# A change to a kernel

A Trainium2 kernel in raw Bass. Each change is traced through the code before it is run; then its result is given, and at the end why.

## The inputs

The reference program's inputs, by name, type and shape:

~~~text
L0_attn_a_x: float32 [4, 2048, 256]
L0_attn_a_W: float32 [256, 256]
L0_attn_a_b: float32 [256]
L0_attn_b_Wq: float32 [1024, 256]
L0_attn_b_bq: float32 [1024]
L0_attn_b_Wk: float32 [1024, 256]
L0_attn_b_bk: float32 [1024]
L0_attn_b_Wv: float32 [1024, 256]
L0_attn_b_bv: float32 [1024]
L0_attn_b_Wo: float32 [256, 1024]
L0_attn_b_bo: float32 [256]
L0_ffn_W_r: float32 [256, 256]
L0_ffn_W_k: float32 [256, 256]
L0_ffn_W_v: float32 [256, 256]
L0_ffn_mu_r: float32 [256]
L0_ffn_mu_k: float32 [256]
~~~

## The kernel

This version passes the check below. Parts that the changes do not touch are left out, as marked.

~~~python
from contextlib import ExitStack
import concourse.bass as bass
import numpy as np
from concourse import mybir
F32 = mybir.dt.float32
F32R = mybir.dt.float32r
F16 = mybir.dt.float16
BF16 = mybir.dt.bfloat16
U32 = mybir.dt.uint32
ALU = mybir.AluOpType
ACT = mybir.ActivationFunctionType
AX = mybir.AxisListType
P = 128
BATCH, SEQ, C = 4, 2048, 256
NBLK = BATCH * SEQ // P
BPB = SEQ // P
CK = C // P
EPS = 1e-5
HEADS, HD = 16, 64
QKV = HEADS * HD
GROUP = 4
NG = HEADS // GROUP
SCALE = 1.0 / float(np.sqrt(HD))
MASKED = -1e30
W_TOP = 2.0**4
O_TOP = 2.0**10
S_LEAST = 2.0**-16
O_LEAST = 2.0**-40
BIAS_SHARE = 2.0**-8
EXPONENT = 0x7F800000
class Need:
    def __init__(self, eng):
        self.eng = eng
    def __call__(self, sem, count):
        if not isinstance(count, int) or count > 0:
            self.eng.wait_ge(sem, count)
def identity(nc, pool, tile, made, n=1):
    nc.gpsimd.memset(tile[:, :], 0.0).then_inc(made, 1)
    pool.wait_ge(made, n)
    nc.gpsimd.affine_select(out=tile[:, :], in_=tile[:, :], compare_op=ALU.not_equal, fill=1.0,
                            base=0, pattern=[[-1, P]], channel_multiplier=1).then_inc(made, 1)
def ffn_constants(nc, stack):
    def sb(what, shape, dt=F32):
        return stack.enter_context(nc.sbuf_tensor(f"ffn_{what}", shape, dt))
    return (sb("w_h", [P, 2, CK, C], F32R), sb("w_l", [P, 2, CK, C], F32R), sb("w_v", [P, CK, C]),
            sb("mu", [P, 2, CK]), sb("mu_rest", [P, 2, CK]), sb("ident", [P, P]))
def ffn_phase(nc, sems, name, x_in, x_out, tiles, weights=None, value=None, side=None):
    CB = 4
    N = CB * P
    CHUNKS = NBLK // CB
    CPB = CHUNKS // BATCH
    SLOTS = 6
    AHEAD = 4
    R, K = 0, 1
    HIGH, LOW = 0, 1
    TERMS = ((HIGH, HIGH), (LOW, HIGH), (HIGH, LOW))
    RUN = range(-AHEAD, CHUNKS + 3)
    BEHIND_NTH = {(R, 1): 0, (K, 1): 1, (R, 0): 2, (K, 0): 3}
    BEHIND_LAST = (3, 1)
    MIX_NTH = {(K, 1): 0, (K, 0): 1, (R, 0): 2, (R, 1): 3}
    MIX_LAST = {K: 1, R: 3}
    MIXED_LAST = (2, 3)
    MATRIX_NTH = {K: 0, R: 1}
    def sem(what):
        return sems.enter_context(nc.semaphore(f"{name}_{what}"))
    def done(c, nth=0, of=1):
        return of * c + nth + 1
    def last_first(c, h):
        return done(c, 1 - h, 2)
    def in_turn(c, h):
        return done(c, h, 2)
    def real(c):
        return 0 <= c < CHUNKS
    with ExitStack() as mem:
        def sb(what, shape, dt=F32):
            return mem.enter_context(nc.sbuf_tensor(f"{name}_{what}", shape, dt))
        def bank(what):
            return mem.enter_context(nc.psum_tensor(f"{name}_{what}", [P, 2, 512], F32))
        x = sb("x", [P, SLOTS, CB, C])
        xn = sb("xn", [P, 2, CB, C])
        stats = sb("stats", [P, 2, CB, 6])
        mv = sb("mv", [P, 2, CB, 2])
        veps = sb("veps", [P, 2, CB])
        rstd = sb("rstd", [P, 2, CB])
        shift = sb("shift", [P, 2, CB])
        power = sb("power", [P, CB])
        eps = sb("eps", [P, CB])
        zero = sb("zero", [P, 2, CK, 1])
        behind = sb("behind", [P, 2, CK, 2 * N + 1])
        mix = sb("mix", [P, 2, CK, N])
# ... lines 91 to 96 left out
        w_h, w_l, w_v, mu, mu_rest, ident = tiles
        WR, WK = range(2)
        t_ps = bank("t_ps")
        k_ps = bank("k_ps")
        r_ps = bank("r_ps")
        v_ps = bank("v_ps")
# ... lines 103 to 119 left out
        low_made = sem("low_made")
        k_done = sem("k_done")
        relu_made = sem("relu_made")
        act_made = sem("act_made")
        r_done = sem("r_done")
        gate_made = sem("gate_made")
        v_done = sem("v_done")
        gated_made = sem("gated_made")
        x_made = sem("x_made")
        READY = 3 if weights is None else 5
        if weights is not None:
            w_raw = sb("w_raw", [P, 2, CK, C])
            consts = sem("consts")
            rest_made = sem("rest_made")
        if value is not None:
            value_wt, value_b = value
            wa = sb("wa", [P, CK, C])
            ba = sb("ba", [P, C])
            vb = sb("vb", [P, BATCH, C])
            value_in = sem("value_in")
            wa_in = sem("wa_in")
            va_stats = sem("va_stats")
            va_mv = sem("va_mv")
            va_veps = sem("va_veps")
            va_rstd = sem("va_rstd")
            va_xn = sem("va_xn")
            va_t = sem("va_t")
            va_xt = sem("va_xt")
            va_done = sem("va_done")
            vb_made = sem("vb_made")
        def loads(c):
            return 32 * (c // SLOTS) + 16
        def stores(c):
            return 32 * (c // SLOTS) + 32
        def chunk(ap, c):
            return ap[:, c * CB:(c + 1) * CB, :]
        def halved(tile, c, h):
            return tile[:, c % SLOTS, 2 * h:2 * h + 2, :].rearrange("p a c -> p (a c)")
        block = mem.enter_context(nc.Block())
        @block.sync
        def _(sp):
            need = Need(sp)
            if value is not None:
                sp.dma_start(xn[:, 0, :, :], x_in[1, 0:NBLK:BPB, :].partition_broadcast(P)).then_inc(value_in, 16)
            def fetch(c):
                if real(c):
                    need(moved[c % SLOTS], stores(c - SLOTS))
                    sp.dma_start(x[:, c % SLOTS, :, :], chunk(x_in, c)).then_inc(moved[c % SLOTS], 16)
            def store(c):
                if real(c):
                    sp.wait_ge(x_made, in_turn(c, 1))
                    sp.dma_start(chunk(x_out, c), x[:, c % SLOTS, :, :]).then_inc(moved[c % SLOTS], 16)
            for c in RUN:
                store(c - 1)
                fetch(c + AHEAD)
                if side is not None:
                    side.sync(sp, c)
            for c in range(CHUNKS - SLOTS, CHUNKS):
                sp.wait_ge(moved[c % SLOTS], stores(c))
        @block.gpsimd
        def _(pool):
            need = Need(pool)
            nc.gpsimd.memset(power[:, :], -0.5).then_inc(ready, 1)
            nc.gpsimd.memset(eps[:, :], EPS).then_inc(ready, 1)
            nc.gpsimd.memset(zero[:, :, :, :], 0.0).then_inc(ready, 1)
            if weights is not None:
                identity(nc, pool, ident, ready, 4)
            pool.wait_ge(ready, 3)
            if value is not None:
                pool.wait_ge(va_mv, 1)
                nc.gpsimd.tensor_tensor(veps[:, 1, :], mv[:, 1, :, 1], eps[:, :], ALU.add).then_inc(va_veps, 1)
                pool.wait_ge(va_veps, 1)
                nc.gpsimd.tensor_tensor(rstd[:, 1, :], veps[:, 1, :], power[:, :], ALU.pow).then_inc(va_rstd, 1)
            def std_of(c):
                if real(c):
                    pool.wait_ge(mv_made, c + 1)
                    need(xn_made, 2 * (c - 1))
                    nc.gpsimd.tensor_tensor(veps[:, c % 2, :], mv[:, c % 2, :, 1], eps[:, :],
                                            ALU.add).then_inc(veps_made, 1)
                    pool.wait_ge(veps_made, c + 1)
                    nc.gpsimd.tensor_tensor(rstd[:, c % 2, :], veps[:, c % 2, :], power[:, :],
                                            ALU.pow).then_inc(rstd_made, 1)
            def add_gated(c, h):
                if real(c):
                    pool.wait_ge(gated_made, in_turn(c, h))
                    nc.gpsimd.tensor_tensor(halved(x, c, h), halved(x, c, h), gated[:, c % 2, h, :],
                                            ALU.add).then_inc(x_made, 1)
            for c in RUN:
                add_gated(c - 2, 1)
                std_of(c + 2)
                add_gated(c - 1, 0)
        @block.vector
        def _(dve):
            need = Need(dve)
            if value is not None:
                dve.wait_ge(value_in, 16)
                for j in range(CB):
                    last = nc.vector.bn_stats(stats[:, 1, j, :], xn[:, 0, j, :])
                last.then_inc(va_stats, 1)
                dve.wait_ge(va_stats, 1)
                for j in range(CB):
                    last = nc.vector.bn_aggr(mv[:, 1, j, :], stats[:, 1, j, :])
                last.then_inc(va_mv, 1)
                dve.wait_ge(va_rstd, 1)
                for j in range(CB):
                    last = nc.vector.tensor_scalar(xn[:, 0, j, :], xn[:, 0, j, :], mv[:, 1, j, 0:1],
                                                   rstd[:, 1, j:j + 1], ALU.subtract, ALU.mult)
                last.then_inc(va_xn, 1)
            if weights is not None:
                dve.wait_ge(consts, 16 * 4)
                nc.vector.tensor_scalar(mu_rest[:, :, :], mu[:, :, :], -1.0, 1.0, ALU.mult, ALU.add).then_inc(rest_made, 1)
                dve.wait_ge(w_high, 1)
                nc.vector.tensor_tensor(w_l[:, :, :, :], w_raw[:, :, :, :], w_h[:, :, :, :].bitcast(F32),
                                        ALU.subtract).then_inc(w_low, 1)
            if value is not None:
                for b in range(BATCH):
                    dve.wait_ge(va_done, b + 1)
                    nc.vector.tensor_tensor(vb[:, b, :], (k_ps, v_ps)[b // 2][:, b % 2, 0:C],
                                            ba[:, :], ALU.add).then_inc(vb_made, 1)
            def take(c):
                if value is not None and real(c):
                    dve.wait_ge(moved[c % SLOTS], loads(c))
                    dve.wait_ge(vb_made, c // CPB + 1)
                    row = vb[:, c // CPB, :].unsqueeze(1).broadcast_to([P, CB, C])
                    nc.vector.tensor_tensor(x[:, c % SLOTS, :, :], x[:, c % SLOTS, :, :], row,
                                            ALU.add).then_inc(valued, 1)
            def moments(c):
                if real(c):
                    if value is not None:
                        dve.wait_ge(valued, c + 1)
                    else:
                        dve.wait_ge(moved[c % SLOTS], loads(c))
                    need(shift_made, c - 1)
                    for j in range(CB):
                        last = nc.vector.bn_stats(stats[:, c % 2, j, :], x[:, c % SLOTS, j, :])
                    last.then_inc(stats_made, 1)
# ... lines 256 to 260 left out
            def shift_of(c):
                if real(c):
                    dve.wait_ge(rstd_made, c + 1)
                    need(xn_made, 2 * (c - 1))
                    nc.vector.scalar_tensor_tensor(shift[:, c % 2, :], mv[:, c % 2, :, 0], -1.0, rstd[:, c % 2, :],
                                                   ALU.mult, ALU.mult).then_inc(shift_made, 1)
            def mixed(c, m, k):
                if real(c):
                    dve.wait_ge(behind_made, done(c, BEHIND_LAST[k], 4))
                    dve.wait_ge(edge_made, c // 2 + 1)
                    need(high_made, done(c - 1, MATRIX_NTH[m], 2))
                    need(low_made, done(c - 1, MATRIX_NTH[m], 2))
                    at = c % 2 * N
                    nc.vector.scalar_tensor_tensor(mix[:, m, k, :], t_ps[:, k, :], mu[:, m, k:k + 1],
                                                   behind[:, m, k, at:at + N], ALU.mult,
                                                   ALU.add).then_inc(mix_made, 1)
            def low_of(c, m):
                if real(c):
                    dve.wait_ge(high_made, done(c, MATRIX_NTH[m], 2))
                    need((r_done, k_done)[m], done(c - 2, 1, 2))
                    nc.vector.tensor_tensor(mix_l[:, c % 2, m, :, :], mix[:, m, :, :],
                                            mix_h[:, c % 2, m, :, :].bitcast(F32),
                                            ALU.subtract).then_inc(low_made, 1)
            def gate_value(c, h):
                if real(c):
                    dve.wait_ge(gate_made, last_first(c, h))
                    dve.wait_ge(v_done, in_turn(c, h))
                    need(x_made, in_turn(c - 2, h))
                    nc.vector.tensor_tensor(gated[:, c % 2, h, :], v_ps[:, h, :], gate[:, c % 2, h, :],
                                            ALU.mult).then_inc(gated_made, 1)
            for c in RUN:
                low_of(c, K)
                gate_value(c - 2, 1)
                moments(c + 2)
                low_of(c, R)
                mixed(c + 1, K, 1)
                gate_value(c - 1, 0)
                shift_of(c + 2)
                take(c + 3)
                mixed(c + 1, K, 0)
                mixed(c + 1, R, 0)
                mixed(c + 1, R, 1)
                if side is not None:
                    side.vector(dve, c)
        @block.scalar
        def _(act_e):
            need = Need(act_e)
            if value is not None:
                act_e.dma_start(wa[:, :, :], value_wt.rearrange("(k p) c -> p k c", p=P)).then_inc(wa_in, 16)
                act_e.dma_start(ba[:, :], value_b.partition_broadcast(P)).then_inc(wa_in, 16)
            if weights is not None:
                wr_t, wk_t, wv_t, mu_r, mu_k = weights
                for w, ap in ((WR, wr_t), (WK, wk_t)):
                    act_e.dma_start(w_raw[:, w, :, :], ap.rearrange("(k p) c -> p k c", p=P)).then_inc(consts, 16)
                act_e.dma_start(mu[:, R, :], mu_r).then_inc(consts, 16)
                act_e.dma_start(mu[:, K, :], mu_k).then_inc(consts, 16)
                act_e.dma_start(w_v[:, :, :], wv_t.rearrange("(k p) c -> p k c", p=P)).then_inc(wv_in, 16)
                act_e.wait_ge(consts, 16 * 4)
                nc.scalar.activation(w_h[:, :, :, :], w_raw[:, :, :, :], ACT.Copy).then_inc(w_high, 1)
            if value is not None:
                act_e.wait_ge(va_t, BATCH)
                for b in range(BATCH):
                    nc.scalar.activation(mix[:, b // 2, :, (b % 2) * P:(b % 2 + 1) * P],
                                         t_ps[:, :, b * P:(b + 1) * P], ACT.Copy).then_inc(va_xt, 1)
            if weights is not None:
                act_e.wait_ge(rest_made, 1)
            def edge(c):
                if real(c) and c % 2 == 0:
                    need(mix_made, done(c - 2, 3, 4))
                    if c % CPB == 0:
                        act_e.wait_ge(ready, 3)
                        nc.scalar.activation(behind[:, :, :, 0:1], zero[:, :, :, :], ACT.Copy).then_inc(edge_made, 1)
                    else:
                        act_e.wait_ge(behind_made, done(c - 1, 3, 4))
                        nc.scalar.activation(behind[:, :, :, 0:1], behind[:, :, :, 2 * N:2 * N + 1],
                                             ACT.Copy).then_inc(edge_made, 1)
            def behind_of(c, m, k):
                if real(c):
                    act_e.wait_ge(t_done, last_first(c, k))
                    need(mix_made, done(c - 2, MIX_NTH[m, k], 4))
                    if c % 2 == 1:
                        act_e.wait_ge(edge_made, c // 2 + 1)
                    at = c % 2 * N + 1
                    nc.scalar.activation(behind[:, m, k, at:at + N], t_ps[:, k, :], ACT.Copy,
                                         scale=mu_rest[:, m, k:k + 1]).then_inc(behind_made, 1)
            def high_of(c, m):
                if real(c):
                    act_e.wait_ge(mix_made, done(c, MIX_LAST[m], 4))
                    need((r_done, k_done)[m], done(c - 2, 1, 2))
                    nc.scalar.activation(mix_h[:, c % 2, m, :, :], mix[:, m, :, :], ACT.Copy).then_inc(high_made, 1)
            def normalize(c, part):
                if real(c):
                    act_e.wait_ge(shift_made, c + 1)
                    need(t_done, last_first(c - 2, 0))
                    if value is not None and c == 0:
                        act_e.wait_ge(va_t, BATCH)
                    for j in (2 * part, 2 * part + 1):
                        last = nc.scalar.activation(xn[:, c % 2, j, :], x[:, c % SLOTS, j, :], ACT.Identity,
                                                    bias=shift[:, c % 2, j:j + 1], scale=rstd[:, c % 2, j:j + 1])
                    last.then_inc(xn_made, 1)
            def relu_of(c, m):
                if real(c):
                    act_e.wait_ge(k_done, done(c, m, 2))
                    need(act_made, in_turn(c - 1, m))
                    nc.scalar.activation(relu[:, m, :], k_ps[:, m, :], ACT.Relu).then_inc(relu_made, 1)
            def square_of(c, m):
                if real(c):
                    act_e.wait_ge(relu_made, done(c, m, 2))
                    need(v_done, in_turn(c - 2, 1))
                    nc.scalar.activation(act[:, c % 2, m, :], relu[:, m, :], ACT.Square).then_inc(act_made, 1)
            def sigmoid_of(c, h):
                if real(c):
                    act_e.wait_ge(r_done, last_first(c, h))
                    need(gated_made, in_turn(c - 2, h))
                    nc.scalar.activation(gate[:, c % 2, h, :], r_ps[:, h, :], ACT.Sigmoid).then_inc(gate_made, 1)
            for c in RUN:
                normalize(c + 2, 0)
# ... lines 378 to 389 left out
                square_of(c + 1, 0)
                square_of(c + 1, 1)
                if side is not None:
                    side.scalar(act_e, c)
        @block.tensor
        def _(pe):
            need = Need(pe)
            w_parts = (w_h, w_l)
            if weights is not None:
                pe.wait_ge(ready, READY)
            if value is not None:
                pe.wait_ge(va_xn, 1)
                for b in range(BATCH):
                    for k in range(CK):
                        last = nc.tensor.transpose(t_ps[:, k, b * P:(b + 1) * P],
                                                   xn[:, 0, b, k * P:(k + 1) * P], ident[:, :])
                    last.then_inc(va_t, 1)
                pe.wait_ge(va_xt, BATCH)
                pe.wait_ge(wa_in, 32)
                for b in range(BATCH):
                    for k in range(CK):
                        last = nc.tensor.matmul((k_ps, v_ps)[b // 2][:, b % 2, 0:C],
                                                mix[:, b // 2, k, (b % 2) * P:(b % 2 + 1) * P], wa[:, k, :],
                                                start=k == 0, stop=k == CK - 1)
                    last.then_inc(va_done, 1)
            def transposes(c, k):
                if real(c):
                    pe.wait_ge(xn_made, 2 * (c + 1))
                    need(mix_made, done(c - 1, MIXED_LAST[k], 4))
                    for j in range(CB):
                        last = nc.tensor.transpose(t_ps[:, k, j * P:(j + 1) * P],
                                                   xn[:, c % 2, j, k * P:(k + 1) * P], ident[:, :])
                    last.then_inc(t_done, 1)
            def keys_of(c, m):
                if real(c):
                    pe.wait_ge(low_made, done(c, MATRIX_NTH[K], 2))
                    need(relu_made, done(c - 1, m, 2))
                    if weights is not None and c == 0:
                        pe.wait_ge(w_low, 1)
                        pe.wait_ge(vb_made, BATCH)
                    for n, (wp, xp) in enumerate(TERMS):
                        for k in range(CK):
# ... lines 432 to 470 left out
class Prepared:
    QN, KN, VN, ON = range(4)
    def __init__(self, nc, sems, held, wq_t, wk_t, wv_t, wo_t, bq, bk):
        def sb(what, shape, dt=F32):
            return held.enter_context(nc.sbuf_tensor(f"pre_{what}", shape, dt))
        def sem(what):
            return sems.enter_context(nc.semaphore(f"pre_{what}"))
# ... lines 478 to 491 left out
        self.w_up = sb("w_up", [P, 4])
        self.s_scale = sb("s_scale", [P, 1])
        self.o_down = sb("o_down", [P, 1])
        self.spill = nc.dram_tensor("w_max_of_partitions", (P, 4), F32, kind="Internal").ap()
        self.raw_in = sem("raw_in")
        self.w_maxed = sem("w_maxed")
        self.spilled = sem("spilled")
        self.all_in = sem("all_in")
        self.chain = sem("chain")
        self.w_upped = sem("w_upped")
        self.w_high = sem("w_high")
        self.w_low = sem("w_low")
    SPILL_AT, SCALE_AT = 3, 5
    CAST_AT = (6, 8, 10, 12)
    def sync(self, sp, c):
        if c == 0:
            for n, ap in enumerate(self.sources):
                sp.dma_start(self.raw[:, n, :].rearrange("p (k c) -> p k c", k=ap.shape[0] // P),
                             ap.rearrange("(k p) c -> p k c", p=P)).then_inc(self.raw_in, 16)
            for n, ap in enumerate(self.bias_sources):
                sp.dma_start(self.bias[:, n, :], ap).then_inc(self.raw_in, 16)
        if c == self.SPILL_AT:
            sp.wait_ge(self.w_maxed, 1)
            sp.dma_start(self.spill, self.w_max[:, :]).then_inc(self.spilled, 16)
        if c == self.SPILL_AT + 1:
            sp.wait_ge(self.spilled, 16)
            sp.dma_start(self.w_all[:, :], self.spill.rearrange("p n -> (p n)").partition_broadcast(P))\
                .then_inc(self.all_in, 16)
    def target(self, n):
        if n == self.ON:
            return (self.wo_h[:, :, :].rearrange("p a c -> p (a c)"), self.wo_l[:, :, :].rearrange("p a c -> p (a c)"),
                    self.raw[:, n, :])
        cols = slice(n * QKV, (n + 1) * QKV)
        return (self.w_h[:, :, cols], self.w_l[:, :, cols], self.raw[:, n, :].rearrange("p (k c) -> p k c", k=CK))
    def vector(self, dve, c):
        nc = self.nc
        if c in (1, 2):
            dve.wait_ge(self.raw_in, 16 * 6)
            for n in (2 * c - 2, 2 * c - 1):
                nc.vector.tensor_reduce(self.w_max[:, n:n + 1], self.raw[:, n, :], AX.X, ALU.max,
                                        apply_absolute_value=True)
        if c == 2:
            nc.vector.tensor_reduce(self.b_max[:, :], self.bias[:, :, :], AX.X, ALU.max,
                                    apply_absolute_value=True).then_inc(self.chain, 1)
            dve.wait_ge(self.chain, 1)
            nc.vector.scalar_tensor_tensor(self.w_max[:, 0:2], self.b_max[:, :], BIAS_SHARE, self.w_max[:, 0:2],
                                           ALU.mult, ALU.max).then_inc(self.w_maxed, 1)
        if c == self.SCALE_AT:
            w_pow, w_up = self.w_pow, self.w_up
            dve.wait_ge(self.all_in, 16)
            nc.vector.tensor_reduce(self.w_top[:, :], self.w_all[:, :].rearrange("p (q n) -> p n q", n=4), AX.X,
                                    ALU.max).then_inc(self.chain, 1)
            dve.wait_ge(self.chain, 2)
            nc.vector.tensor_scalar(w_pow[:, :].bitcast(U32), self.w_top[:, :].bitcast(U32), EXPONENT, None,
                                    ALU.bitwise_and).then_inc(self.chain, 1)
            dve.wait_ge(self.chain, 3)
            nc.vector.tensor_scalar(w_pow[:, 0:2], w_pow[:, 0:2], S_LEAST, 1.0 / W_TOP, ALU.max, ALU.mult)
            nc.vector.tensor_scalar(w_pow[:, 2:3], w_pow[:, 2:3], O_LEAST, 1.0 / W_TOP, ALU.max, ALU.mult)
            nc.vector.tensor_scalar(w_pow[:, 3:4], w_pow[:, 3:4], O_LEAST, 1.0 / O_TOP, ALU.max,
                                    ALU.mult).then_inc(self.chain, 1)
            dve.wait_ge(self.chain, 4)
            nc.vector.reciprocal(w_up[:, :], w_pow[:, :]).then_inc(self.w_upped, 1)
            dve.wait_ge(self.w_upped, 1)
            nc.vector.tensor_scalar(self.bias[:, 0, :], self.bias[:, 0, :], w_up[:, 0:1], None, ALU.mult)
            nc.vector.tensor_scalar(self.bias[:, 1, :], self.bias[:, 1, :], w_up[:, 1:2], None, ALU.mult)
            nc.vector.scalar_tensor_tensor(self.s_scale[:, :], w_pow[:, 0:1], -SCALE, w_pow[:, 1:2], ALU.mult, ALU.mult)
            nc.vector.tensor_tensor(self.o_down[:, :], w_pow[:, 2:3], w_pow[:, 3:4], ALU.mult)
        if c - 1 in self.CAST_AT:
            n = self.CAST_AT.index(c - 1)
            high, low, raw = self.target(n)
            dve.wait_ge(self.w_high, n + 1)
            nc.vector.scalar_tensor_tensor(low, raw, w_up_of(self, n), high, ALU.mult,
                                           ALU.subtract).then_inc(self.w_low, 1)
    def scalar(self, act, c):
        if c in self.CAST_AT:
            n = self.CAST_AT.index(c)
            high, low, raw = self.target(n)
            act.wait_ge(self.w_upped, 1)
            self.nc.scalar.activation(high, raw, ACT.Copy, scale=w_up_of(self, n)).then_inc(self.w_high, 1)
def w_up_of(prepared, n):
    return prepared.w_up[:, n:n + 1]
def attention_phase(nc, sems, x_in, x_out, pre, bv, bo, cos, sin):
    SB = 4
    NS = NBLK // SB
    SPB = SEQ // (SB * P)
    STEPS = NS * NG
    WCOLS = QKV // P
    VE = HD + 1
    HI, LO = 0, 1
    TERMS = ((HI, HI), (HI, LO), (LO, HI))
    QC, KC, VC = 0, QKV, 2 * QKV
    SLOTS = NG + 2 * SB
    HB = 4
    def sem(what):
        return sems.enter_context(nc.semaphore(f"at_{what}"))
    with ExitStack() as mem:
        def sb(what, shape, dt=F32):
            return mem.enter_context(nc.sbuf_tensor(f"at_{what}", shape, dt))
        def pb(what, shape):
            return mem.enter_context(nc.psum_tensor(f"at_{what}", shape, F32))
# ... lines 592 to 603 left out
        stats = sb("stats", [P, SB, 6])
        mv = sb("mv", [P, SB, 2])
        veps = sb("veps", [P, SB])
        rstd = sb("rstd", [P, SB])
        shift = sb("shift", [P, SB])
        power = sb("power", [P, SB])
        eps = sb("eps", [P, SB])
# ... lines 611 to 678 left out
        MADE = 10
        OUT_BIAS_MADE = 11
        block = mem.enter_context(nc.Block())
        STEPS_RUN = range(-2 * NG, STEPS + 6)
        def step(t):
            return 0 <= t < STEPS
        def big(S):
            return 0 <= S < NS
        def turned(n):
            return 16 * (n // 2 + 1)
        def xt_ready(S):
            return 16 * (S // 2 + 1)
        def tab_ready(S):
            return 32 * (S // 2 + 1)
        def own(t, b):
            return NG + SB * (t % 2) + b
        @block.sync
        def _(sp):
            need = Need(sp)
            sp.dma_start(bv_cols[:, :], bv).then_inc(const_in, 16)
            sp.dma_start(out_bias[:, :], bo.partition_broadcast(P)).then_inc(const_in, 16)
            def turn_p(t, b):
                if step(t):
                    n = 4 * t + b
                    sp.wait_ge(p_low, n + 1)
                    need(pv_done, n - 1)
                    sp.dma_start(pt[:, n % 2, :, :, :, :].rearrange("p e h s t -> p (e h s) t"),
                                 halves[:, n % HB, :, :, :].rearrange("p e h k -> p (e h k)"),
                                 transpose=True).then_inc(pt_in[n % 2], 16)
            def turn_context(t):
                if step(t):
                    sp.wait_ge(ct_low, t + 1)
                    need(o_done, SB * (t // NG - 1))
                    sp.dma_start(ct[:, t // NG % 2, t % NG, :, :, :, :].rearrange("p e b a t -> p (e b a) t"),
                                 c_halves[:, :, :, :].rearrange("p e b c -> p (e b c)"),
                                 transpose=True).then_inc(ct_in, 16)
            def turn_x(S):
                if big(S):
                    sp.wait_ge(x_low, S + 1)
                    need(v_done[1], NG * (S - 1))
                    sp.dma_start(xt[:, S % 2, :, :, :, :].rearrange("p e b k t -> p (e b k) t"),
                                 x_halves[:, :, :, :].rearrange("p e b c -> p (e b c)"),
                                 transpose=True).then_inc(xt_in[S % 2], 16)
            def load_x(S):
                if big(S):
                    need(x_low, S)
                    sp.dma_start(x_ln[:, :, :], x_in[:, SB * S:SB * (S + 1), :]).then_inc(ln_in, 16)
            def load_tables(S):
                if big(S):
                    for n in range(4):
                        need(q_made[n], NG * (S - 1))
                        need(k_made[n], NG * (S - 1))
                    at = SB * P * (S % SPB)
                    for e, table in enumerate((cos, sin)):
                        sp.dma_start(tables[:, S % 2, e, :], table[:, at:at + SB * P]).then_inc(tab_in[S % 2], 16)
            def load_residual(i):
                if step(i):
                    need(stored[i % 2], 16 * (i // 2))
                    sp.dma_start(x_res[:, i % 2, :], x_in[:, i, :]).then_inc(res_in[i % 2], 16)
            def store(i):
                if step(i):
                    sp.wait_ge(x_made, i + 1)
                    sp.dma_start(x_out[:, i, :], x_res[:, i % 2, :]).then_inc(stored[i % 2], 16)
# ... lines 742 to 757 left out
            for r in range(2):
                sp.wait_ge(stored[r], 16 * NBLK // 2)
        @block.gpsimd
        def _(pool):
            need = Need(pool)
            nc.gpsimd.memset(power[:, :], -0.5)
            nc.gpsimd.memset(eps[:, :], EPS).then_inc(made, 1)
            nc.gpsimd.memset(masks[:, :, :], 0.0).then_inc(made, 1)
            nc.gpsimd.memset(rows[:, :], 0.0).then_inc(made, 1)
            pool.wait_ge(made, 3)
            nc.gpsimd.memset(masks[:, 0, 0:P], MASKED).then_inc(made, 1)
            past = dict(compare_op=ALU.is_ge, fill=MASKED, base=0, pattern=[[1, P]], channel_multiplier=-1)
            until = dict(compare_op=ALU.is_ge, fill=MASKED, base=0, pattern=[[-1, P]], channel_multiplier=1)
            for kind, half, rule in ((0, 1, until), (1, 0, past), (1, 1, until)):
                part = masks[:, kind, half * P:(half + 1) * P]
                nc.gpsimd.affine_select(out=part, in_=part, **rule).then_inc(made, 1)
            nc.gpsimd.memset(kt[:, :, 0:NG, :], 0.0).then_inc(made, 1)
            nc.gpsimd.memset(v_h[:, 0:NG, :, 0:HD], 0.0)
            nc.gpsimd.memset(v_h[:, :, :, HD:VE], 1.0).then_inc(made, 1)
            nc.gpsimd.memset(v_l[:, 0:NG, :, :], 0.0).then_inc(made, 1)
            def key_product(t, n):
                if step(t):
                    r = t // NG % 2
                    pool.wait_ge(tab_in[r], tab_ready(t // NG))
                    pool.wait_ge(k_copied, t + 1)
                    need(k_roped[n // 2], t)
                    nc.gpsimd.tensor_tensor(k_by[:, n, :], k_first[:, :], tables[:, r, n // 3, :],
                                            ALU.mult).then_inc(k_made[n], 1)
            def query_product(t, n):
                if step(t):
                    r = t // NG % 2
                    pool.wait_ge(tab_in[r], tab_ready(t // NG))
                    pool.wait_ge(q_copied, t + 1)
                    need(q_roped[n // 2], t)
                    nc.gpsimd.tensor_tensor(q_by[:, n, :], q_first[:, :], tables[:, r, n // 3, :],
                                            ALU.mult).then_inc(q_made[n], 1)
            def key(t, half):
                if step(t):
                    pool.wait_ge(k_made[2 * half], t + 1)
                    pool.wait_ge(k_made[2 * half + 1], t + 1)
                    need(s_done, 2 * t - 2)
                    need(k_carried, t - 1)
                    nc.gpsimd.tensor_tensor(kt[:, half, own(t, 0):own(t, 0) + SB, :].rearrange("p s t -> p (s t)"),
                                            k_by[:, 2 * half, :], k_by[:, 2 * half + 1, :],
                                            (ALU.subtract, ALU.add)[half]).then_inc(k_roped[half], 1)
            def query(t, half):
                if step(t):
                    pool.wait_ge(q_made[2 * half], t + 1)
                    pool.wait_ge(q_made[2 * half + 1], t + 1)
                    need(s_done, 2 * t - 2)
                    nc.gpsimd.tensor_tensor(qt[:, t % 2, half, :], q_by[:, 2 * half, :], q_by[:, 2 * half + 1, :],
                                            (ALU.subtract, ALU.add)[half]).then_inc(q_roped[half], 1)
            def inverse_std(S):
                if big(S):
                    pool.wait_ge(mv_made, 2 * (S + 1))
                    need(xn_made, S)
                    nc.gpsimd.tensor_tensor(veps[:, :], mv[:, :, 1], eps[:, :], ALU.add).then_inc(veps_made, 1)
                    pool.wait_ge(veps_made, S + 1)
                    nc.gpsimd.tensor_tensor(rstd[:, :], veps[:, :], power[:, :], ALU.pow).then_inc(rstd_made, 1)
            def after_p_low(t, b):
                if step(t):
                    pool.wait_ge(p_low, 4 * t + b + 1)
            def context_low(t):
                if step(t):
                    pool.wait_ge(ct_high, t + 1)
                    nc.gpsimd.tensor_tensor(c_halves[:, 1, :, :], ctx[:, t % 2, :, :], c_halves[:, 0, :, :],
                                            ALU.subtract).then_inc(ct_low, 1)
            for t in STEPS_RUN:
                S, g = divmod(t, NG)
# ... lines 827 to 841 left out
        def _(dve):
# ... lines 843 to 846 left out
            dve.wait_ge(ob_done, 1)
            nc.vector.tensor_tensor(out_bias[:, :], c_ps[:, 0:C], out_bias[:, :], ALU.add).then_inc(out_bias_made, 1)
            dve.wait_ge(out_bias_made, 1)
            nc.vector.tensor_scalar(out_bias[:, :], out_bias[:, :], pre.w_up[:, 2:3], pre.w_up[:, 3:4], ALU.mult,
                                    ALU.mult).then_inc(out_bias_made, 1)
            dve.wait_ge(out_bias_made, 2)
            nc.vector.tensor_copy(bias_parts[:, :], out_bias[:, :]).then_inc(out_bias_made, 1)
            dve.wait_ge(out_bias_made, 3)
            nc.vector.tensor_tensor(out_bias[:, :], out_bias[:, :], bias_parts[:, :],
                                    ALU.subtract).then_inc(out_bias_made, 1)
            dve.wait_ge(out_bias_made, 4)
            nc.vector.tensor_copy(bias_parts[32:64, :], out_bias[32:64, :]).then_inc(out_bias_made, 1)
            nc.vector.tensor_copy(bias_parts[64:P, :], out_bias[64:P, :]).then_inc(out_bias_made, 1)
            dve.wait_ge(out_bias_made, 6)
            nc.vector.tensor_tensor(out_bias[64:P, :], out_bias[64:P, :], bias_parts[64:P, :],
                                    ALU.subtract).then_inc(out_bias_made, 1)
            dve.wait_ge(out_bias_made, 7)
            nc.vector.tensor_copy(bias_parts[64:P, :], out_bias[64:P, :]).then_inc(out_bias_made, 1)
# ... lines 865 to 879 left out
            def p_low_of(t, b):
                if step(t):
                    n = 4 * t + b
                    dve.wait_ge(p_high, n + 1)
                    nc.vector.tensor_tensor(halves[:, n % HB, 1, :, :], prob[:, n % 2, :, :], halves[:, n % HB, 0, :, :],
                                            ALU.subtract).then_inc(p_low, 1)
            def context(t, b):
                if step(t):
# ... lines 888 to 893 left out
                    nc.vector.tensor_tensor(ctx[:, t % 2, b, :].rearrange("p (h d) -> p h d", d=HD),
                                            src[:, :, 0:HD], inv[:, :, :].broadcast_to([P, GROUP, HD]),
                                            ALU.mult).then_inc(ctx_made, 1)
            def moments(S, part):
                if big(S):
# ... lines 899 to 907 left out
            def shift_of(S):
                if big(S):
                    dve.wait_ge(rstd_made, S + 1)
                    need(xn_made, S)
                    nc.vector.scalar_tensor_tensor(shift[:, :], mv[:, :, 0], -1.0, rstd[:, :], ALU.mult,
                                                   ALU.mult).then_inc(shift_made, 1)
            def x_low_of(S):
                if big(S):
                    dve.wait_ge(x_high, S + 1)
                    nc.vector.tensor_tensor(x_halves[:, 1, :, :], x_ln[:, :, :], x_halves[:, 0, :, :],
                                            ALU.subtract).then_inc(x_low, 1)
            def residual(i):
                if step(i):
                    dve.wait_ge(o_done, i + 1)
                    dve.wait_ge(res_in[i % 2], 16 * (i // 2 + 1))
                    nc.vector.scalar_tensor_tensor(x_res[:, i % 2, :], o_ps[:, 0:C], pre.o_down[:, :],
                                                   x_res[:, i % 2, :], ALU.mult, ALU.add).then_inc(x_made, 1)
            def v_low_of(t, half):
                if step(t):
                    dve.wait_ge(v_high[half], t + 1)
                    at = own(t, 2 * half)
                    nc.vector.tensor_tensor(v_l[:, at:at + 2, :, :],
                                            pr_ps[:, half, :].rearrange("p (b h d) -> p b h d", b=2, d=HD),
                                            v_h[:, at:at + 2, :, 0:HD], ALU.subtract).then_inc(v_low[half], 1)
            def key_product(t, n):
                if step(t):
                    r, g = t // NG % 2, t % NG
                    dve.wait_ge(tab_in[r], tab_ready(t // NG))
                    dve.wait_ge(k_done[1], t + 1)
                    need(k_roped[n // 2], t)
                    nc.vector.scalar_tensor_tensor(k_by[:, n, :], pr_ps[:, 1, :], bias[:, 1, 2 * g + 1:2 * g + 2],
                                                   tables[:, r, n % 2, :], ALU.add, ALU.mult).then_inc(k_made[n], 1)
            def query_product(t, n):
                if step(t):
                    r, g = t // NG % 2, t % NG
                    dve.wait_ge(tab_in[r], tab_ready(t // NG))
                    dve.wait_ge(q_done[1], t + 1)
                    need(q_roped[n // 2], t)
                    nc.vector.scalar_tensor_tensor(q_by[:, n, :], pr_ps[:, 1, :], bias[:, 0, 2 * g + 1:2 * g + 2],
                                                   tables[:, r, n % 2, :], ALU.add, ALU.mult).then_inc(q_made[n], 1)
            for t in STEPS_RUN:
                S, g = divmod(t, NG)
# ... lines 950 to 977 left out
        def _(act):
            need = Need(act)
            def exponentials(t, b):
                if step(t):
                    n = 4 * t + b
                    act.wait_ge(top_made, n + 1)
                    for h in range(GROUP):
                        last = nc.scalar.activation(prob[:, n % 2, h, :], prob[:, n % 2, h, :], ACT.Exp,
                                                    bias=top[:, n % 2, h:h + 1], scale=-1.0)
                    last.then_inc(p_made, 1)
            def p_high_of(t, b):
                if step(t):
                    n = 4 * t + b
                    act.wait_ge(p_made, n + 1)
                    need(pt_in[n % 2], turned(n - HB))
                    nc.scalar.activation(halves[:, n % HB, 0, :, :], prob[:, n % 2, :, :], ACT.Copy)\
                        .then_inc(p_high, 1)
            def v_high_of(t, half):
                if step(t):
# ... lines 997 to 1000 left out
                    nc.scalar.activation(v_h[:, at:at + 2, :, 0:HD],
                                         pr_ps[:, half, :].rearrange("p (b h d) -> p b h d", b=2, d=HD),
                                         ACT.Copy).then_inc(v_high[half], 1)
            def carry_keys(t):
                if step(t):
                    act.wait_ge(k_roped[0], t + 1)
                    act.wait_ge(k_roped[1], t + 1)
                    act.wait_ge(s_done, 2 * t + 1)
                    nc.scalar.activation(kt[:, :, t % NG, :], kt[:, :, own(t, SB - 1), :], ACT.Copy)\
                        .then_inc(k_carried, 1)
            def carry_values(t):
                if step(t):
                    act.wait_ge(v_low[1], t + 1)
                    act.wait_ge(pv_done, 4 * t + 1)
                    nc.scalar.activation(v_h[:, t % NG, :, :], v_h[:, own(t, SB - 1), :, :], ACT.Copy)
                    nc.scalar.activation(v_l[:, t % NG, :, :], v_l[:, own(t, SB - 1), :, :], ACT.Copy)\
                        .then_inc(v_carried, 1)
            def context_high(t):
                if step(t):
                    act.wait_ge(ctx_made, 4 * t + 4)
                    need(ct_in, 16 * t)
                    nc.scalar.activation(c_halves[:, 0, :, :], ctx[:, t % 2, :, :], ACT.Copy).then_inc(ct_high, 1)
            def key_copy(t):
                if step(t):
                    g = t % NG
                    act.wait_ge(k_done[0], t + 1)
                    need(k_made[0], t)
                    need(k_made[3], t)
                    nc.scalar.activation(k_first[:, :], pr_ps[:, 0, :], ACT.Identity,
                                         bias=bias[:, 1, 2 * g:2 * g + 1]).then_inc(k_copied, 1)
# ... lines 1031 to 1038 left out
            def normalize(S):
                if big(S):
                    act.wait_ge(shift_made, S + 1)
                    for blk in range(SB):
                        last = nc.scalar.activation(x_ln[:, blk, :], x_ln[:, blk, :], ACT.Identity,
                                                    bias=shift[:, blk:blk + 1], scale=rstd[:, blk:blk + 1])
                    last.then_inc(xn_made, 1)
            def x_high_of(S):
                if big(S):
                    act.wait_ge(xn_made, S + 1)
                    need(xt_in[(S - 1) % 2], xt_ready(S - 1))
                    nc.scalar.activation(x_halves[:, 0, :, :], x_ln[:, :, :], ACT.Copy).then_inc(x_high, 1)
            for t in STEPS_RUN:
                S, g = divmod(t, NG)
# ... lines 1053 to 1105 left out
            def keys_of(t, half):
                if step(t):
                    r = t // NG % 2
                    pe.wait_ge(xt_in[r], xt_ready(t // NG))
                    need(v_low[half], t)
                    project(r, KC + t % NG * 2 * P, half, k_done[half])
# ... lines 1112 to 1185 left out
def build(nc, x, wa_t, ba, wq_t, bq, wk_t, bk, wv_t, bv, wo_t, bo, wr_t, wkk_t, wvv_t, mu_r, mu_k, cos, sin, out):
    x1 = nc.dram_tensor("x_after_ffn", (P, NBLK, C), F32, kind="Internal").ap()
    x2 = nc.dram_tensor("x_after_attention", (P, NBLK, C), F32, kind="Internal").ap()
# ... lines 1189 to 1196 left out
def rope_tables():
    freq = (1.0 / np.power(np.float32(10000.0), np.arange(0, HD, 2, dtype=np.float32) / np.float32(HD))).astype(np.float32)
    angle = np.arange(SEQ, dtype=np.float32)[:, None] * freq[None, :]
    lay = lambda a: np.ascontiguousarray(np.tile(a.astype(np.float32).T, (GROUP, 1)))
    return lay(np.cos(angle)), lay(np.sin(angle))
def by_halves(w):
    return w.reshape((NG, GROUP, 2, HD // 2) + w.shape[1:]).swapaxes(1, 2).reshape(w.shape)
def kernel(**inputs):
# ... lines 1205 to 1223 left out
    args = [nc.dram_tensor(f"in_{n}", v.shape, _mybir.dt.from_np(v.dtype), kind="ExternalInput").ap()
            for n, v in arrays.items()]
    out = nc.dram_tensor("out_x", (P, NBLK, C), _mybir.dt.float32, kind="ExternalOutput").ap()
# ... lines 1227 to 1231 left out
~~~

## The check

Each version is built for the chip and then run in the instruction-level simulator with its race detector on. The run must end, and the outputs must be finite and agree with the reference within bounds. A version can fail by a data race, a semaphore race, a deadlock, NaN or inf, wrong values, a read of memory that it has not written, or a refusal by the build. The simulator fills memory that was never written with NaN and refuses most reads of bytes that still belong to an earlier tile.

## Change 1, to the kernel above

~~~diff
--- before.py
+++ after.py
@@ -129,13 +129,18 @@
         READY = 3 if weights is None else 5
         if weights is not None:
             w_raw = sb("w_raw", [P, 2, CK, C])
-            consts = sem("consts")
+            w_in = sem("w_in")
+            mu_in = sem("mu_in")
             rest_made = sem("rest_made")
         if value is not None:
             value_wt, value_b = value
             wa = sb("wa", [P, CK, C])
             ba = sb("ba", [P, C])
             vb = sb("vb", [P, BATCH, C])
+            va = sb("va", [BATCH, C])
+            va_moments = sb("va_moments", [BATCH, 6])
+            va_mean = sb("va_mean", [BATCH, 2])
+            va_stds = sb("va_stds", [BATCH, 2])
             value_in = sem("value_in")
             wa_in = sem("wa_in")
             va_stats = sem("va_stats")
@@ -160,7 +165,7 @@
         def _(sp):
             need = Need(sp)
             if value is not None:
-                sp.dma_start(xn[:, 0, :, :], x_in[1, 0:NBLK:BPB, :].partition_broadcast(P)).then_inc(value_in, 16)
+                sp.dma_start(va[:, :], x_in[1, 0:NBLK:BPB, :]).then_inc(value_in, 16)
             def fetch(c):
                 if real(c):
                     need(moved[c % SLOTS], stores(c - SLOTS))
@@ -187,9 +192,10 @@
             pool.wait_ge(ready, 3)
             if value is not None:
                 pool.wait_ge(va_mv, 1)
-                nc.gpsimd.tensor_tensor(veps[:, 1, :], mv[:, 1, :, 1], eps[:, :], ALU.add).then_inc(va_veps, 1)
+                nc.gpsimd.tensor_tensor(va_stds[:, 0:1], va_mean[:, 1:2], eps[0:BATCH, 0:1], ALU.add).then_inc(va_veps, 1)
                 pool.wait_ge(va_veps, 1)
-                nc.gpsimd.tensor_tensor(rstd[:, 1, :], veps[:, 1, :], power[:, :], ALU.pow).then_inc(va_rstd, 1)
+                nc.gpsimd.tensor_tensor(va_stds[:, 1:2], va_stds[:, 0:1], power[0:BATCH, 0:1],
+                                        ALU.pow).then_inc(va_rstd, 1)
             def std_of(c):
                 if real(c):
                     pool.wait_ge(mv_made, c + 1)
@@ -213,29 +219,24 @@
             need = Need(dve)
             if value is not None:
                 dve.wait_ge(value_in, 16)
-                for j in range(CB):
-                    last = nc.vector.bn_stats(stats[:, 1, j, :], xn[:, 0, j, :])
-                last.then_inc(va_stats, 1)
+                nc.vector.bn_stats(va_moments[:, :], va[:, :]).then_inc(va_stats, 1)
                 dve.wait_ge(va_stats, 1)
-                for j in range(CB):
-                    last = nc.vector.bn_aggr(mv[:, 1, j, :], stats[:, 1, j, :])
-                last.then_inc(va_mv, 1)
+                nc.vector.bn_aggr(va_mean[:, :], va_moments[:, :]).then_inc(va_mv, 1)
                 dve.wait_ge(va_rstd, 1)
-                for j in range(CB):
-                    last = nc.vector.tensor_scalar(xn[:, 0, j, :], xn[:, 0, j, :], mv[:, 1, j, 0:1],
-                                                   rstd[:, 1, j:j + 1], ALU.subtract, ALU.mult)
-                last.then_inc(va_xn, 1)
+                nc.vector.tensor_scalar(va[:, :], va[:, :], va_mean[:, 0:1], va_stds[:, 1:2], ALU.subtract,
+                                        ALU.mult).then_inc(va_xn, 1)
+            def value_of(b):
+                dve.wait_ge(va_done, b + 1)
+                nc.vector.tensor_tensor(vb[:, b, :], v_ps[:, b // 2, b % 2 * C:(b % 2 + 1) * C], ba[:, :],
+                                        ALU.add).then_inc(vb_made, 1)
             if weights is not None:
-                dve.wait_ge(consts, 16 * 4)
+                dve.wait_ge(mu_in, 32)
                 nc.vector.tensor_scalar(mu_rest[:, :, :], mu[:, :, :], -1.0, 1.0, ALU.mult, ALU.add).then_inc(rest_made, 1)
                 dve.wait_ge(w_high, 1)
                 nc.vector.tensor_tensor(w_l[:, :, :, :], w_raw[:, :, :, :], w_h[:, :, :, :].bitcast(F32),
                                         ALU.subtract).then_inc(w_low, 1)
             if value is not None:
-                for b in range(BATCH):
-                    dve.wait_ge(va_done, b + 1)
-                    nc.vector.tensor_tensor(vb[:, b, :], (k_ps, v_ps)[b // 2][:, b % 2, 0:C],
-                                            ba[:, :], ALU.add).then_inc(vb_made, 1)
+                value_of(0)
             def take(c):
                 if value is not None and real(c):
                     dve.wait_ge(moved[c % SLOTS], loads(c))
@@ -300,6 +301,9 @@
                 mixed(c + 1, K, 0)
                 mixed(c + 1, R, 0)
                 mixed(c + 1, R, 1)
+                if value is not None and c == -2:
+                    for b in range(1, BATCH):
+                        value_of(b)
                 if side is not None:
                     side.vector(dve, c)
         @block.scalar
@@ -307,21 +311,24 @@
             need = Need(act_e)
             if value is not None:
                 act_e.dma_start(wa[:, :, :], value_wt.rearrange("(k p) c -> p k c", p=P)).then_inc(wa_in, 16)
+            if weights is not None:
+                wr_t, wk_t, wv_t, mu_r, mu_k = weights
+                act_e.dma_start(mu[:, R, :], mu_r).then_inc(mu_in, 16)
+                act_e.dma_start(mu[:, K, :], mu_k).then_inc(mu_in, 16)
+            if value is not None:
                 act_e.dma_start(ba[:, :], value_b.partition_broadcast(P)).then_inc(wa_in, 16)
             if weights is not None:
-                wr_t, wk_t, wv_t, mu_r, mu_k = weights
                 for w, ap in ((WR, wr_t), (WK, wk_t)):
-                    act_e.dma_start(w_raw[:, w, :, :], ap.rearrange("(k p) c -> p k c", p=P)).then_inc(consts, 16)
-                act_e.dma_start(mu[:, R, :], mu_r).then_inc(consts, 16)
-                act_e.dma_start(mu[:, K, :], mu_k).then_inc(consts, 16)
+                    act_e.dma_start(w_raw[:, w, :, :], ap.rearrange("(k p) c -> p k c", p=P)).then_inc(w_in, 16)
                 act_e.dma_start(w_v[:, :, :], wv_t.rearrange("(k p) c -> p k c", p=P)).then_inc(wv_in, 16)
-                act_e.wait_ge(consts, 16 * 4)
+            if value is not None:
+                act_e.wait_ge(va_t, 1)
+                nc.scalar.activation(mix[:, 0, :, :].rearrange("p k (b t) -> p k b t", b=BATCH),
+                                     t_ps[:, :, 0:BATCH].unsqueeze(3).broadcast_to([P, CK, BATCH, P]),
+                                     ACT.Copy).then_inc(va_xt, 1)
+            if weights is not None:
+                act_e.wait_ge(w_in, 32)
                 nc.scalar.activation(w_h[:, :, :, :], w_raw[:, :, :, :], ACT.Copy).then_inc(w_high, 1)
-            if value is not None:
-                act_e.wait_ge(va_t, BATCH)
-                for b in range(BATCH):
-                    nc.scalar.activation(mix[:, b // 2, :, (b % 2) * P:(b % 2 + 1) * P],
-                                         t_ps[:, :, b * P:(b + 1) * P], ACT.Copy).then_inc(va_xt, 1)
             if weights is not None:
                 act_e.wait_ge(rest_made, 1)
             def edge(c):
@@ -353,7 +360,7 @@
                     act_e.wait_ge(shift_made, c + 1)
                     need(t_done, last_first(c - 2, 0))
                     if value is not None and c == 0:
-                        act_e.wait_ge(va_t, BATCH)
+                        act_e.wait_ge(va_t, 1)
                     for j in (2 * part, 2 * part + 1):
                         last = nc.scalar.activation(xn[:, c % 2, j, :], x[:, c % SLOTS, j, :], ACT.Identity,
                                                     bias=shift[:, c % 2, j:j + 1], scale=rstd[:, c % 2, j:j + 1])
@@ -399,17 +406,15 @@
                 pe.wait_ge(ready, READY)
             if value is not None:
                 pe.wait_ge(va_xn, 1)
-                for b in range(BATCH):
-                    for k in range(CK):
-                        last = nc.tensor.transpose(t_ps[:, k, b * P:(b + 1) * P],
-                                                   xn[:, 0, b, k * P:(k + 1) * P], ident[:, :])
-                    last.then_inc(va_t, 1)
-                pe.wait_ge(va_xt, BATCH)
+                for k in range(CK):
+                    last = nc.tensor.transpose(t_ps[:, k, 0:BATCH], va[:, k * P:(k + 1) * P], ident[0:BATCH, 0:BATCH])
+                last.then_inc(va_t, 1)
+                pe.wait_ge(va_xt, 1)
                 pe.wait_ge(wa_in, 32)
                 for b in range(BATCH):
                     for k in range(CK):
-                        last = nc.tensor.matmul((k_ps, v_ps)[b // 2][:, b % 2, 0:C],
-                                                mix[:, b // 2, k, (b % 2) * P:(b % 2 + 1) * P], wa[:, k, :],
+                        last = nc.tensor.matmul(v_ps[:, b // 2, b % 2 * C:(b % 2 + 1) * C],
+                                                mix[:, 0, k, b * P:(b + 1) * P], wa[:, k, :],
                                                 start=k == 0, stop=k == CK - 1)
                     last.then_inc(va_done, 1)
             def transposes(c, k):
@@ -501,10 +506,10 @@
         self.w_upped = sem("w_upped")
         self.w_high = sem("w_high")
         self.w_low = sem("w_low")
-    SPILL_AT, SCALE_AT = 3, 5
-    CAST_AT = (6, 8, 10, 12)
+    SPILL_AT, SCALE_AT = 4, 6
+    CAST_AT = (7, 9, 11, 13)
     def sync(self, sp, c):
-        if c == 0:
+        if c == 1:
             for n, ap in enumerate(self.sources):
                 sp.dma_start(self.raw[:, n, :].rearrange("p (k c) -> p k c", k=ap.shape[0] // P),
                              ap.rearrange("(k p) c -> p k c", p=P)).then_inc(self.raw_in, 16)
@@ -525,9 +530,9 @@
         return (self.w_h[:, :, cols], self.w_l[:, :, cols], self.raw[:, n, :].rearrange("p (k c) -> p k c", k=CK))
     def vector(self, dve, c):
         nc = self.nc
-        if c in (1, 2):
+        if c in (2, 3):
             dve.wait_ge(self.raw_in, 16 * 6)
-            for n in (2 * c - 2, 2 * c - 1):
+            for n in (2 * c - 4, 2 * c - 3):
                 nc.vector.tensor_reduce(self.w_max[:, n:n + 1], self.raw[:, n, :], AX.X, ALU.max,
                                         apply_absolute_value=True)
         if c == 2:
~~~

### Trace

1. Hunks in order.
- `consts` splits into `w_in` and `mu_in`; new SBUF tiles `va` [4,256], `va_moments`, `va_mean`, `va_stds`.
- SP loads `va` without broadcast (`value_in`).
- Pool add and pow move to `va_stds`, partitions 0..3.
- VectorE normalises `va`; new `value_of(b)` reads `v_ps[:, b // 2, b % 2 * C:...]`; `mu_in` wait; only `value_of(0)` runs before the loop.
- `value_of(1..3)` run at the end of trip c = -2.
- ScalarE DMAs reordered; one broadcast copy `t_ps` to `mix[:, 0]` (`va_t` 1, `va_xt` 1), placed before the `w_h` copy (`w_in` 32).
- `normalize(0)` waits `va_t` 1.
- TensorE: two transposes into `t_ps[:, k, 0:4]`; all four products go to `v_ps`.
- `Prepared`: `SPILL_AT`, `SCALE_AT`, `CAST_AT` and the raw load move one trip later.
- The `w_max` reduces move to c = 2, 3; the following `if c == 2` stays.

2. Normalising `va`. `x_in[1, 0:64:16, :]` gives 4 rows of 256, the shape of `va`. The chain is `value_in` 16, `bn_stats`, `va_stats` 1, `bn_aggr`, `va_mv` 1, Pool add, `va_veps` 1, Pool pow, `va_rstd` 1, `tensor_scalar`, `va_xn` 1. Every new tile is written before its first read. `eps` and `power` are covered by `pool.wait_ge(ready, 3)`. All operands start at partition 0 and Pool touches SBUF only. Closed.

3. Split semaphores. `mu_in` gets two DMAs and `dve.wait_ge(mu_in, 32)` takes the total. `w_in` gets two and `act_e.wait_ge(w_in, 32)` takes the total. `wa_in` still gets two and is awaited at 32. Does VectorE, which no longer waits on the weight DMAs, read `w_raw` early? `dve.wait_ge(w_high, 1)` follows the ScalarE copy, which follows `w_in` 32. `ba` reaches `value_of` through `pe.wait_ge(wa_in, 32)` and `va_done`. No partial count is awaited.

4. Transposes and broadcast copy. The input `va[:, k*128:(k+1)*128]` is [4,128], the output [128,4] fp32, the identity [4,4]. `va_t` rises once, after k = 1. ScalarE reads columns 0..3 of both `t_ps` banks, exactly what was written, with a step-0 last dimension on the source. It writes `mix[:, 0]` as [128,2,4,128], 512 columns per k. The matmul takes `mix[:, 0, k, b*128:(b+1)*128]`, in which every column holds batch b's vector, so every output partition gets the same row, as before. `pe.wait_ge(va_xt, 1)` precedes the products and `transposes(0, k)`, so `t_ps` is not rewritten under the copy. `mixed(0, R, k)` rewrites `mix[:, 0]` only after `behind_made`, which follows `t_done`, raised by TensorE transposes issued after these matmuls.

5. Bank layout of the products. `v_ps` is [128, 2, 512] fp32, so each index of the middle dimension is 2 KiB, one bank.
- b = 0: bank 0, columns 0..255, `va_done` 1.
- b = 1: bank 0, columns 256..511, `va_done` 2.
- b = 2: bank 1, columns 0..255, `va_done` 3.
- b = 3: bank 1, columns 256..511, `va_done` 4.
Before the change each b had its own bank, `(k_ps, v_ps)[b // 2][:, b % 2, 0:C]`. Does `start=True` of b = 1 spoil b = 0? It clears the bank's written-bits, not its data, and b = 0's group has already issued its last matmul. The sums stay right.

6. Does `value_of(0)` read bank 0 while TensorE writes it? It waits `dve.wait_ge(va_done, b + 1)`, that is 1, then reads `v_ps[:, 0, 0:256]` on all 128 partitions. TensorE's `for b in range(BATCH)` loop holds no wait, so the two b = 1 matmuls into `v_ps[:, 0, 256:512]` follow at once. VectorE's earlier waits are `value_in`, `va_stats`, `va_rstd`, `mu_in` and `w_high`. The chain behind `w_high` is the ScalarE copy, `w_in` 32 and `va_t` 1; it reaches TensorE only up to the transposes. Nothing there implies `va_done` 2. In the other direction TensorE's first wait on `vb_made` is in `keys_of(0)`, after all eight matmuls. The Trainium skill, "PSUM — Partial Sum Buffer", states that two engines on one bank and quadrant collide even at disjoint columns, and that PSUM is to be guarded by bank rather than by address. The read and the b = 1 writes share bank 0 on all four quadrants, with no order either way.

7. The later reads, at c = -2. `value_of(1)` waits `va_done` 2, when bank 0 is finished. `value_of(2)` waits 3 and reads bank 1 while b = 3 writes it. By then VectorE has run `take(0)`, `moments(0)`, `shift_of(0)` and `take(1)`; `mixed(-1, ...)` is not real, so no printed wait passes through `t_done`. This is a second unordered pair of the same kind. `value_of(3)` waits 4 and is safe.

8. Could moving `value_of(1..3)` deadlock? CHUNKS = 16 and CPB = 4. `take(0)` at c = -3 and `take(1)` at c = -2 need `vb_made` 1, given before the loop. `take(4)` at c = 1 needs 2 and `take(15)` needs 4; both are given at c = -2. `keys_of(0)` needs 4, and `va_done` 4 precedes it on TensorE. ScalarE now waits `va_t` before `w_h`; that chain needs `va_xn`, which VectorE raises before its `w_high` wait. No cycle forms. The order of the TensorE loop and of `values` is left out.

9. `w_max`. At c = 2 the reduces give n = 0, 1, then `chain` 1, then the combine on `w_max[:, 0:2]`, which raises `w_maxed`. Columns 2, 3 are written at c = 3 with no increment. Does the spill at c = 4 read them unordered, given that `sp.wait_ge(self.w_maxed, 1)` no longer covers them? `store(c - 1)` comes before `side.sync` in the same trip. `store(3)` waits `x_made` ≥ `in_turn(3, 1)` = 8. That comes from `add_gated(3, 1)`, which waits `gated_made` 8, raised by `gate_value(3, 1)` in VectorE's trip c = 5. The same skill page calls the VectorE queue strict FIFO, and two trips of VectorE work lie between the reduces and that increment. The line `sp.wait_ge(x_made, in_turn(c, 1))` closes it.

10. The shifted schedule. SP trip 1 does `store(0)`, needing `gate_value(0, 1)` at VectorE trip 2, which precedes `side.vector(2)` and its `raw_in` 96 wait. SP trip 5 does `store(4)`, needing `gate_value(4, 1)` at trip 6, ahead of the `all_in` wait there. Casts run at 7, 9, 11, 13 and the low parts at 8, 10, 12, 14, all inside RUN (-4..18), with four `w_low` increments. Which phase receives `side` and `value` is set in `build`, left out.

11. Weighing. Values, semaphore totals and wait cycles hold up, and the `w_max` suspicion closes. The packing of two batches per bank leaves `value_of(0)` unordered with the b = 1 matmuls on bank 0 of `v_ps`. That missing order holds on every schedule and comes before the main loop. `value_of(2)` against b = 3 on bank 1 ranks second. The forecast is a failure by PSUM bank conflict, first at `value_of(0)`.

Verdict before the run: it fails with a data race (chance of passing: 12 in 100).

### Result

The version failed with a data race.

~~~text
PsumBankConflict: PSUM bank conflict (core 0): DVE READ(f1_v_ps) and the earlier PE WRITE(f1_v_ps) both use PSUM bank 6, partitions 0-31, and nothing orders them: the earlier instruction is PE instruction #6 and engine DVE is only synchronized with PE instructions through #4.
Prior Instruction I-1914 :  PE Matmult out=[dt.float32@f1_v_ps_set+256:[[1024, 128], [1, 256]]] in=[dt.float32@f1_wa_set+256:[[512, 128], [1, 256]], dt.float32@f1_mix_set+640:[[2048, 128], [1, 128]]] start_tensor_calc=False stop_tensor_calc=True tile_size=(128, 128) tile_position=(0, 0)  update:S[f1_va_done]++1
Current Instruction I-297 : DVE TensorTensor wait:S[f1_va_done]>=1 out=[dt.float32@f1_vb_set:[[1024, 128], [1, 256]]] in=[dt.float32@f1_v_ps_set:[[1024, 128], [1, 256]], dt.float32@f1_ba_set:[[256, 128], [1, 256]]] op=AluOpType.add  update:S[f1_vb_made]++1
~~~

## Trying a fix

Step 6 found this fault: PE instruction #6 is the second b = 1 product (`v_ps` +256, `va_done` 2), while VectorE, released by `va_done` 1, knows PE only through #4. Step 7's bank 1 pair is alike. Each read must await its bank's last product.

~~~diff
--- before.py
+++ after.py
@@ -227,5 +227,5 @@
                                         ALU.mult).then_inc(va_xn, 1)
             def value_of(b):
-                dve.wait_ge(va_done, b + 1)
+                dve.wait_ge(va_done, b // 2 * 2 + 2)
                 nc.vector.tensor_tensor(vb[:, b, :], v_ps[:, b // 2, b % 2 * C:(b % 2 + 1) * C], ba[:, :],
                                         ALU.add).then_inc(vb_made, 1)
~~~

The waits become 2, 2, 4, 4, so both products of a bank precede either read, and the packing stays. TensorE raises all four counts without waiting for VectorE inside that loop, so no cycle forms; later `va_done` increments follow the counted ones. The remaining risk is a fault hidden behind this one, chiefly `w_maxed`, raised before columns 2 and 3 of `w_max` are written; the `x_made` chain appears to order that spill. Chance of passing: 88 in 100.

The patched version passed the check.

The pass confirms the waits 2, 2, 4, 4 in the simulator; the patched version was not run on a chip. The patch cures the fault and keeps two batches per bank. It gives up the overlap of `value_of(0)` with the b = 1 products and of `value_of(2)` with b = 3; no run tested that second pair alone. That each read must await its bank's last product is too strict: a product that waits for the earlier read of its bank would be ordered as well (not run). `w_maxed` still rises one trip before columns 2 and 3 of `w_max` are reduced; moving `if c == 2:` to 3 would cover them directly (not run).

## Why change 1 failed

The deciding rule, in the Trainium skill, "PSUM — Partial Sum Buffer": two engines on one bank and quadrant collide even at disjoint columns. On a chip an overlap raises `PSUM_COLLISION` and the read can return wrong data (not run). The original kernel had the same per-batch wait, `b + 1`; one bank per batch, `(k_ps, v_ps)[b // 2][:, b % 2, 0:C]`, made it enough.

The trace in hindsight. Step 6 decided it, on the bank layout of step 5. Step 9 miscounts: the reduces end VectorE's trip 3 and `gate_value(3, 1)` is the second call of trip 5, so trip 4 and one call lie between, not two trips; its conclusion is unaffected. The result settles that the build accepts the new operands, and that this pair is met before the step 7 pair, which no run shows. Step 8 rested on the left-out TensorE loop order, step 10 on the left-out `build`. The patched version differs from the failing one only in the `va_done` counts, so the `w_max` closure of step 9 and the absence of deadlock hold in the simulator.

To carry over. When a change packs several matmul outputs into one 2 KiB PSUM bank, check that each VectorE or ScalarE access is ordered, before or after, with every TensorE write to that bank in the same quadrants, not only with the write to its own columns.
